# A change to a kernel

A Trainium2 kernel in raw Bass. Each change is traced through the code before it is run; then its result is given, and at the end why.

## The inputs

From the reference program:

~~~python
kernel_name = 'mk_xattn_ffn_d2_seqx_r8_b82d88'
~~~

The reference program's inputs, by name, type and shape:

~~~text
x: float32 [1, 1024, 128]
ctx_1024: float32 [1, 6404, 128]
L0_xattn_ln_m_g: float32 [128]
L0_xattn_ln_m_b: float32 [128]
L0_xattn_ln_l_g: float32 [128]
L0_xattn_ln_l_b: float32 [128]
L0_xattn_Wq: float32 [128, 1024]
L0_xattn_Wkv: float32 [128, 2048]
L0_xattn_Wout: float32 [1024, 128]
L0_ffn_controller: float32 [128, 32, 4]
L0_ffn_f1: float32 [128, 32, 4, 32]
L0_ffn_bias: float32 [32, 4, 32]
L0_ffn_f2: float32 [32, 4, 32, 128]
L1_xattn_w_cq: float32 [128]
L1_xattn_b_cq: float32 []
L1_xattn_w_c: float32 [128]
L1_xattn_b_c: float32 []
L1_xattn_w_q: float32 [128]
L1_xattn_b_q: float32 []
L1_xattn_W_l: float32 [128, 512]
L1_xattn_b_l: float32 [128]
L1_ffn_Wc: float32 [128, 32, 4]
L1_ffn_bc: float32 [32, 4]
L1_ffn_W1: float32 [32, 4, 128, 32]
L1_ffn_b1: float32 [32, 4, 32]
L1_ffn_W2: float32 [32, 4, 128, 32]
L1_ffn_b2: float32 [32, 4, 128]
~~~

## The kernel

This version passes the check below. Parts that the changes do not touch are left out, as marked.

~~~python
import struct
from contextlib import ExitStack
import concourse.bass as bass
from concourse import mybir
F32 = mybir.dt.float32
F16 = mybir.dt.float16
BF16 = mybir.dt.bfloat16
ALU = mybir.AluOpType
ACT = mybir.ActivationFunctionType
AX = mybir.AxisListType
P = 128
TOKENS, CONTEXT, D = 1024, 6404, 128
TOKEN_TILES = TOKENS // P
CTX_TILES = CONTEXT // P
# ... lines 15 to 17 left out
HEADS, DH = 16, 64
INNER = HEADS * DH
KEYS = CONTEXT + TOKENS
FULL_TILES = CTX_TILES + TOKEN_TILES
KEY_TILES = FULL_TILES + 1
LATENT_COL = CTX_TILES * P
BANK = 512
K_CHUNKS = -(-KEYS // BANK)
VCOLS = 2 * DH + 1
HALF = TOKENS // 2
PAIRS = FULL_TILES // 2
UNITS = 2 * (PAIRS + 1)
SCALE = DH ** -0.5
LIFT = 6.931471805599453 / SCALE
# ... lines 32 to 45 left out
class Scope(ExitStack):
# ... lines 47 to 54 left out
    def sem(self, name):
        sem = self.nc.alloc_semaphore(name=f"{self.name}_{name}")
# ... lines 57 to 74 left out
def norm_moments(dve, steps, ns, lo, hi, n=P):
# ... lines 76 to 84 left out
def norm_rstd(dve, steps, ns, lo, hi, turn, n=P):
    var, std, r, a = (t[0:n, lo:hi] for t in (ns.var, ns.std, ns.rstd, ns.a))
    dve.wait_ge(ns.std_ready, turn)
# ... lines 88 to 92 left out
def norm_sqrt(act, ns, lo, hi, turn, n=P):
    act.wait_ge(ns.var_ready, turn)
    act.activation(ns.std[0:n, lo:hi], ns.var[0:n, lo:hi], ACT.Sqrt).then_inc(ns.std_ready, 1)
# ... lines 96 to 101 left out
def stage_prepare(nc, pers, A):
    sc = Scope(nc, "prep", pers.whole)
    with sc:
# ... lines 105 to 110 left out
        NF = 4
        full = sc.sb("full", [P, NF, BANK])
# ... lines 113 to 125 left out
        X, kvh, kvl, ident = pers.X, pers.kvh, pers.kvl, pers.ident
# ... lines 127 to 132 left out
        def _(sp):
            sp.dma_start(X[:, :, :], A["x"][0].rearrange("(t p) d -> p t d", p=P)).then_inc(x_in, 16)
# ... lines 135 to 140 left out
        def _(act):
# ... lines 142 to 147 left out
            for n in range(CL):
                norm_sqrt(act, nk, n * PER, (n + 1) * PER, n + 1)
                if n == CL // 2:
                    act.wait_ge(w_in, 32)
                    act.activation(pers.wk_h[:, :], wkv[:, 0:INNER], ACT.Copy).then_inc(w_high, 1)
                    act.activation(pers.wq_h[:, :], wq[:, :], ACT.Copy).then_inc(w_high, 1)
                    act.activation(pers.wv_h[:, :], wkv[:, INNER:2 * INNER], ACT.Copy).then_inc(w_high, 1)
            norm_sqrt(act, nk, CTX_TILES, CTX_TILES + 1, CL + 1, TAIL)
            act.wait_ge(g_in, 64)
            for c in range(K_CHUNKS):
                act.wait_ge(transposed, c + 1)
                if c >= NF:
                    act.wait_ge(low_ready, c - NF + 1)
                w = width(c)
                parts = []
# ... lines 163 to 170 left out
                for o0, o1, kind in parts:
# ... lines 172 to 175 left out
                    last = act.activation(kvh[:, c * BANK + o0:c * BANK + o1], T[c % NF][:, o0:o1], ACT.Identity,
                                          bias=b, scale=g)
# ... lines 178 to 180 left out
        def _(pool):
# ... lines 182 to 191 left out
        def _(dve):
# ... lines 193 to 238 left out
        def _(pe):
            pe.wait_ge(ident_ready, 1)
            for c in range(K_CHUNKS):
                if c >= NF:
                    pe.wait_ge(high_ready, c - NF + 1)
                for t in tiles_of(c):
                    pe.wait_ge(tile_ready, t + 1)
                    n = TAIL if t == FULL_TILES else P
                    src = ctx[:, t, :] if t < CTX_TILES else lat[:, t - CTX_TILES, :] if t < FULL_TILES else tail[:, :]
                    last = pe.transpose(T[c % NF][:, (t % 4) * P:(t % 4) * P + n], src, ident[0:n, 0:n])
                last.then_inc(transposed, 1)
def stage_attention(nc, pers, A):
    sc = Scope(nc, "att", pers.whole)
    with sc:
        kc = sc.sb("kc", [P, 2, KEY_TILES * P], F16)
        kd = sc.sb("kd", [P, 2, KEY_TILES * P], F16)
        v = sc.sb("v", [P, 2, KEY_TILES, VCOLS], F16)
        qc = sc.sb("qc", [P, 2, TOKENS], F16)
        qd = sc.sb("qd", [P, 2, TOKENS], F16)
        NP, NL = 3, 3
        prob = [sc.sb(f"prob{n}", [P, 2 * BANK]) for n in range(NP)]
# ... lines 260 to 264 left out
        part = sc.sb("part", [P, TOKEN_TILES, K_CHUNKS])
# ... lines 266 to 268 left out
        zeros = sc.sb("zeros", [P, 4 * (DH + 1)], F16)
        warm = sc.sb("warm", [1, 1])
        spare = sc.sb("spare", [P, 10])
        k_high = nc.dram_tensor("k_high", (INNER, KEYS), F16, kind="Internal").ap()
        k_low = nc.dram_tensor("k_low", (INNER, KEYS), F16, kind="Internal").ap()
# ... lines 274 to 282 stand in the diff
        s = {n: sc.sem(n) for n in names}
        (y_ready, y_copied, y_split, constants, filled, scored, exp_done, low_split, high_done, low_done,
         max_scored, max_taken, top_ready, top_spread, top_placed, inverted, normalized, tail_ready,
         v_ready, kd_ready, ident_ready) = (s[n] for n in names)
        kq_out = [sc.sem(f"kq_out{n}") for n in range(NR)]
        v_out = [sc.sem(f"v_out{n}") for n in range(NR)]
        NF = 8
        first_out = [sc.sem(f"first_out{n}") for n in range(NF)]
# ... lines 291 to 321 stand in the diff
            g = n - KQ_TASKS
# ... lines 323 to 331 stand in the diff
            return kc[:, 0, (n - Q_TASKS) * BANK:(n - Q_TASKS) * BANK + twidth(n)]
        block = sc.enter_context(nc.Block())
        @block.sync
        def _(sp):
            def rows(b):
                return slice(b * DH, (b + 1) * DH)
            def write_kq(i, n, high, low, high_out, low_out):
                sp.wait_ge(y_split, i * TASKS + n + 1)
# ... lines 340 to 347 left out
            def write_v(i, n):
                sp.wait_ge(y_split, i * TASKS + n + 1)
# ... lines 350 to 362 left out
            def kq_writes(i, r):
                return OUT0 + 32 * (i - 1) * len(range(r, KQ_TASKS, NR))
            def load_kq(m):
                e = m % 2
                sp.dma_start(kc[0:DH, e, 0:KEYS], k_high[rows(m), :]).then_inc(k_in[e], 16)
# ... lines 368 to 375 stand in the diff
                             v_all[m * P:(m + 1) * P, 0:whole]).then_inc(v_in[e], 16)
                sp.dma_start(v[0:TAIL, e, FULL_TILES, :], v_all[m * P:m * P + TAIL, whole:KEY_TILES * VCOLS])\
                  .then_inc(v_in[e], 16)
            for n in range(KQ_TASKS):
                write_kq(0, n, first_place(n), FIRST_LOW[n % NF], first_high, first_out[n % NF])
            sp.wait_ge(first_high, 16 * KQ_TASKS)
            for r in range(NF):
# ... lines 383 to 400 stand in the diff
                        load_kq(b + 1)
                        if b and not e:
# ... lines 403 to 415 stand in the diff
                            load_v(b + 1)
        @block.gpsimd
        def _(pool):
            def first_low(n):
                pool.wait_ge(y_copied, n + 1)
                full = FIRST_FULL[n % NF]
                if n < KQ_TASKS:
                    w = twidth(n)
                    if n >= NF:
                        pool.wait_ge(first_out[n % NF], 16 * (n // NF))
                    pool.tensor_tensor(FIRST_LOW[n % NF][:, 0:w], full[:, 0:w], first_place(n), op=ALU.subtract)\
                        .then_inc(y_split, 1)
# ... lines 428 to 433 left out
                if w < len(vtiles(n)):
                    last.then_inc(tail_ready, 1)
                    pool.wait_ge(tail_ready, 1)
                    y = full[0:TAIL, w * P:(w + 1) * P].rearrange("p (a d) -> p a d", d=DH)
# ... lines 438 to 444 stand in the diff
            pool.memset(v[:, :, FULL_TILES, :], 0.0).then_inc(filled, 1)
            pool.wait_ge(filled, 2)
            pool.memset(v[0:TAIL, :, FULL_TILES, DH:DH + 1], 1.0).then_inc(v_ready, 1)
            pool.wait_ge(v_ready, 1)
            pool.memset(v[:, :, 0:FULL_TILES, DH:DH + 1], 1.0).then_inc(v_ready, 1)
            for n in range(Q_TASKS, TASKS):
                if n == KQ_TASKS:
                    pool.wait_ge(v_ready, 2)
                first_low(n)
            for r in range(NR):
# ... lines 455 to 461 stand in the diff
                    w = BANK if g % SIDE == PAIRS else 2 * BANK
                    p = prob[g % NP][:, :]
                    if g % SIDE == PAIRS:
                        pool.wait_ge(low_split, SPLIT0 + b * UNITS + g)
                    pool.tensor_tensor(prob_low[g % NL][:, 0:w], p[:, 0:w], p.bitcast(BF16)[:, 1:2 * w:2],
                                       op=ALU.subtract).then_inc(low_split, 1)
# ... lines 468 to 470 left out
        def _(pe):
# ... lines 472 to 487 left out
                    last = pe.matmul(o, tl, wh, start=False, stop=True)
                last.then_inc(y_ready, 1)
            def project(i, n, out):
                if n < KQ_TASKS:
# ... lines 492 to 505 stand in the diff
                pe.wait_ge(top_ready, 2 * m + half + 1)
                for x in range(4):
                    o = Y[:, x * P:(x + 1) * P]
# ... lines 509 to 547 stand in the diff
                    for q in range(4):
                        w = prob_low[g % NL][:, i * BANK + q * P:i * BANK + (q + 1) * P]
                        o = q * (DH + 1)
# ... lines 551 to 612 stand in the diff
            for n in range(4, 4 + SLOTS // 4):
                if n < TASKS:
                    first_task(n)
                for x in (2 * n - 8, 2 * n - 7):
                    first_slot(x)
# ... lines 618 to 620 left out
            for x in range(62, 66):
                first_slot(x)
            pe.wait_ge(kd_ready, 1)
            pe.wait_ge(filled, 1)
            pe.wait_ge(constants, 5)
# ... lines 626 to 639 stand in the diff
                act.wait_ge(y_ready, i * TASKS + n + 1)
                act.activation(dst[:, 0:twidth(n)], src[:, 0:twidth(n)], ACT.Copy).then_inc(y_copied, 1)
            def copy_v(i, n, src):
                r = (n - KQ_TASKS) % NR
                act.wait_ge(y_ready, i * TASKS + n + 1)
                if i == 1 and n < KQ_TASKS + NR:
                    act.wait_ge(v_ready, 2 + NR)
                act.wait_ge(v_out[r], OUT0 + 16 * ((i - 1) * len(range(r, V_TASKS, NR)) + (n - KQ_TASKS) // NR)
# ... lines 648 to 655 left out
            def copy_task(i, n):
                if n < KQ_TASKS:
                    r = n % NR
                    act.wait_ge(kq_out[r], OUT0 + 32 * ((i - 1) * len(range(r, KQ_TASKS, NR)) + n // NR))
                    copy_kq(i, n, Y, stage_h[r])
                else:
# ... lines 662 to 691 stand in the diff
            for n in range(TASKS):
# ... lines 693 to 699 stand in the diff
                else:
                    t0, w = vtiles(n)[0], full_tiles(n)
                    last = act.activation(v[:, :, t0:t0 + w, 0:DH],
                                          src[:, 0:w * P].rearrange("p (t a d) -> p a t d", a=2, d=DH), ACT.Copy)
                    if w < len(vtiles(n)):
                        act.wait_ge(filled, 2)
# ... lines 706 to 709 left out
                    last = act.activation(full[:, 0:w], src[:, 0:w], ACT.Copy)
                    if full_tiles(n) < len(vtiles(n)):
                        last = act.activation(full[0:TAIL, w:w + P], src[0:TAIL, w:w + P], ACT.Copy)
                    last.then_inc(y_copied, 1)
# ... lines 714 to 720 stand in the diff
        def _(dve):
            def split_kq(i, n, high, low):
                dve.wait_ge(y_copied, i * TASKS + n + 1)
                w = twidth(n)
                dve.tensor_tensor(low[:, 0:w], Y[:, 0:w], high[:, 0:w], op=ALU.subtract).then_inc(y_split, 1)
            def split_v(i, n, src):
                r = (n - KQ_TASKS) % NR
                dve.wait_ge(y_copied, i * TASKS + n + 1)
# ... lines 729 to 732 left out
                if w < len(vtiles(n)):
                    y = src[0:TAIL, w * P:(w + 1) * P].rearrange("p (a d) -> p a d", d=DH)
                    last = dve.tensor_tensor(st[0:TAIL, :, w, DH + 1:VCOLS], y, st[0:TAIL, :, w, 0:DH], op=ALU.subtract)
                last.then_inc(y_split, 1)
            def split_task(i, n):
                if n < KQ_TASKS:
# ... lines 739 to 749 stand in the diff
                   .then_inc(top_ready, 1)
            def normalize_half(b, h):
                dve.wait_ge(low_done, LOW0 + b * UNITS + (h + 1) * SIDE)
                sums = O.rearrange("p (j c) -> p j c", c=DH + 1)
                dve.reciprocal(rden[:, :], sums[:, :, DH]).then_inc(inverted, 1)
                dve.wait_ge(inverted, 2 * b + h + 1)
                o = att[:, 4 * h:4 * h + 4, dyn(b * DH, DH)]
# ... lines 757 to 776 stand in the diff
            for r in range(NR):
                dve.memset(spare[:, 4 + r:5 + r], 0.0).then_inc(kq_out[r], OUT0)
                dve.memset(spare[:, 6 + r:7 + r], 0.0).then_inc(v_out[r], OUT0)
            dve.memset(spare[:, 8:9], 0.0).then_inc(constants, 2)
# ... lines 781 to 790 stand in the diff
            for b in range(HEADS):
                head(b, b % 2, b + 1 < HEADS, b // 2 + 1 < HEADS // 2, b // 2)
def stage_attention_out(nc, pers, A):
    sc = Scope(nc, "wout", pers.whole)
    KT = HEADS * DH // P
    with sc:
# ... lines 797 to 799 left out
        Y = [pers.banks[:, 4 + n, 0:D] for n in range(2)]
        w_in, transposed, front_copied, back_copied, multiplied, added = (
            sc.sem(n) for n in ("w_in", "transposed", "front_copied", "back_copied", "multiplied", "added"))
        X, att, ident = pers.X, pers.att, pers.ident
        block = sc.enter_context(nc.Block())
        @block.sync
        def _(sp):
            sp.dma_start(wout[:, :, :], A["wout"].rearrange("(k p) d -> p k d", p=P)).then_inc(w_in, 16)
        @block.tensor
        def _(pe):
# ... lines 810 to 836 left out
        def _(act):
            for j in range(TOKEN_TILES):
                o, i = copy(act, j, 0)
                act.activation(o, i, ACT.Copy).then_inc(front_copied, 1)
        @block.vector
        def _(dve):
# ... lines 843 to 850 left out
def stage_experts(nc, pers, A, name, layer, out=None, ahead=None):
# ... lines 852 to 854 left out
    with sc:
# ... lines 856 to 885 left out
        X, ident = pers.X, pers.ident
        block = sc.enter_context(nc.Block())
        @block.sync
        def _(sp):
# ... lines 890 to 904 left out
            if out is not None:
                view = out[0].rearrange("(t p) d -> p t d", p=P)
                for i in range(2):
                    sp.wait_ge(s["added"], i + 1)
                    sp.dma_start(view[:, 4 * i:4 * i + 4, :], X[:, 4 * i:4 * i + 4, :]).then_inc(s["stored"], 16)
                sp.wait_ge(s["stored"], 32)
        @block.gpsimd
        def _(pool):
# ... lines 913 to 918 left out
        def _(act):
# ... lines 920 to 925 left out
            for i in range(2):
                act.wait_ge(s["transposed"], i + 1)
                act.activation(n_t[:, i * BANK:(i + 1) * BANK], B[i][:, :], ACT.Copy).then_inc(s["copied"], 1)
            act.wait_ge(s["bias_transposed"], 1)
            act.activation(up_bias_t[:, :], B[6][:, 0:EXPERTS], ACT.Copy).then_inc(s["bias_copied"], 1)
            if second:
                for k in range(EXPERTS // W):
                    act.wait_ge(s["down_transposed"], k + 1)
                    act.activation(down[:, 4 * k:4 * k + 4, :], B[6 + k % 2][:, :].rearrange("p (e d) -> p e d", d=D),
                                   ACT.Copy).then_inc(s["down_copied"], 1)
# ... lines 936 to 955 left out
        def _(dve):
# ... lines 957 to 962 left out
            for t in range(TOKEN_TILES):
                normalize(dve, n[:, t, :], X[:, t, :], ns, t).then_inc(s["normalized"], 1)
# ... lines 965 to 969 left out
            for i in range(2):
                dve.wait_ge(s["scored"], i + 1)
                g = slice(i * H, (i + 1) * H)
                bias = control_bias[:, 0:1] if second else 0.0
# ... lines 974 to 1011 left out
        def _(pe):
            for t in range(TOKEN_TILES):
                pe.wait_ge(s["normalized"], t + 1)
# ... lines 1015 to 1018 left out
            for i in range(2):
                pe.wait_ge(s["copied"], i + 1)
                pe.matmul(B[2 + i][:, :], control[:, :], n_t[:, i * BANK:(i + 1) * BANK], start=True, stop=True)\
                  .then_inc(s["scored"], 1)
# ... lines 1023 to 1085 left out
def stage_cross(nc, pers, A):
# ... lines 1087 to 1093 left out
    with sc:
# ... lines 1095 to 1142 left out
        X, ident = pers.X, pers.ident
# ... lines 1144 to 1148 left out
        def rows(t):
            return TAIL if t == CTX_TILES else P
# ... lines 1151 to 1161 left out
        def _(pool):
# ... lines 1163 to 1172 left out
        def _(act):
# ... lines 1174 to 1180 left out
            for i in range(2):
                act.wait_ge(s["transposed"], i + 1)
                act.activation(c_t[:, i * BANK:(i + 1) * BANK], B[i][:, :], ACT.Copy).then_inc(s["copied"], 1)
            act.wait_ge(s["m_ready"], 1)
            act.activation(m_h[:, :], m_t[:, :], ACT.Copy).then_inc(s["m_high"], 1)
            act.wait_ge(pers.ctx_in, 32)
            act.activation(ctx_h[0:TAIL, CTX_TILES, :], tail[:, :], ACT.Copy).then_inc(s["rows_high"], 1)
            for k in range(QC):
                act.wait_ge(s["q_transposed"], k + 1)
                act.activation(q_h[:, k * BANK:k * BANK + width(k)], B[3 + k % 3][:, 0:width(k)], ACT.Copy)\
                   .then_inc(s["q_high"], 1)
                t = slice(4 * k, min(4 * k + 4, CTX_TILES))
                act.activation(ctx_h[:, t, :], ctx[:, t, :], ACT.Copy).then_inc(s["rows_high"], 1)
            act.wait_ge(s["wl_transposed"], 1)
            act.activation(wl_t[:, :, :].rearrange("p k o -> p (k o)"), B[6][:, :], ACT.Copy).then_inc(s["wl_copied"], 1)
# ... lines 1196 to 1215 left out
            act.activation(b_att[:, :], level[:, :], ACT.Exp, bias=neg_all_max[:, 0:1]).then_inc(s["weights_ready"], 1)
# ... lines 1217 to 1220 left out
        def _(dve):
# ... lines 1222 to 1309 left out
        def _(pe):
# ... lines 1311 to 1323 left out
            def score(i, k):
                x = i * QC + k
                if x >= 3:
                    pe.wait_ge(s["stored"], x - 2)
                if i == 0:
                    pe.wait_ge(s["q_split"], k + 1)
                ch, cl = (m[:, i * P:(i + 1) * P] for m in (m_h, m_l))
                r = slice(k * BANK, k * BANK + width(k))
                o = B[x % 3][:, 0:width(k)]
                pe.matmul(o, ch, q_h[:, r], start=True, stop=False)
                pe.matmul(o, ch, q_l[:, r], start=False, stop=False)
                pe.matmul(o, cl, q_h[:, r], start=False, stop=True).then_inc(s["scored"], 1)
# ... lines 1336 to 1363 left out
            for k in range(QC):
                if k >= 3:
                    pe.wait_ge(s["q_split"], k - 2)
                for t in tiles_of(k):
                    n = rows(t)
                    src = ctx[:, t, :] if t < CTX_TILES else tail[:, :]
# ... lines 1370 to 1413 left out
        self.X = sc.sb("X", [P, TOKEN_TILES, D])
        self.ident = sc.sb("ident", [P, P])
        self.banks = sc.ps("banks", [P, 8, BANK])
def for_later_stages(pers, sc):
    pers.ctx = sc.sb("ctx", [P, CTX_TILES, D])
    pers.ctx_tail = sc.sb("ctx_tail", [TAIL, D])
    pers.next_up = sc.sb("next_up", [P, ES, ESIZE])
    pers.next_down = sc.sb("next_down", [P, EXPERTS, SETS * ESIZE])
    pers.ctx_in, pers.next_in = sc.sem("ctx_in"), sc.sem("next_in")
def for_attention(pers, sc):
    pers.kvh = sc.sb("kvh", [P, KEYS], F16)
    pers.kvl = sc.sb("kvl", [P, KEYS], F16)
    pers.wk_h = sc.sb("wk_h", [P, INNER], F16)
    pers.wk_l = sc.sb("wk_l", [P, INNER], F16)
    pers.wq_h = sc.sb("wq_h", [P, INNER], F16)
    pers.wq_l = sc.sb("wq_l", [P, INNER], F16)
    pers.wv_h = sc.sb("wv_h", [P, HEADS * DH], F16)
    pers.wv_l = sc.sb("wv_l", [P, HEADS * DH], F16)
    pers.att = sc.sb("att", [P, TOKEN_TILES, HEADS * DH])
# ... lines 1433 to 1444 left out
        pers = Persistent(whole)
# ... lines 1446 to 1480 left out
~~~

## The check

Each version is built for the chip and then run in the instruction-level simulator with its race detector on. The run must end, and the outputs must be finite and agree with the reference within bounds. A version can fail by a data race, a semaphore race, a deadlock, NaN or inf, wrong values, a read of memory that it has not written, or a refusal by the build. The simulator fills memory that was never written with NaN and refuses most reads of bytes that still belong to an earlier tile.

## Change 1, to the kernel above

~~~diff
--- before.py
+++ after.py
@@ -274,9 +274,9 @@
         q_high = nc.dram_tensor("q_high", (INNER, TOKENS), F16, kind="Internal").ap()
         q_low = nc.dram_tensor("q_low", (INNER, TOKENS), F16, kind="Internal").ap()
         v_all = nc.dram_tensor("v_all", (HEADS * P, KEY_TILES * VCOLS), F16, kind="Internal").ap()
-        S = [pers.banks[:, 2 * n:2 * n + 2, :].rearrange("p b q -> p (b q)") for n in range(2)]
-        X = [pers.banks[:, 4 + n, :] for n in range(2)]
-        Y = pers.banks[:, 6, :]
+        S = [pers.banks[:, n, :] for n in range(3)]
+        X = [pers.banks[:, 3 + n, :] for n in range(4)]
+        Y = X[0]
         O = pers.banks[:, 7, 0:4 * (DH + 1)]
         names = ("y_ready y_copied y_split constants filled scored exp_done low_split high_done low_done "
                  "max_scored max_taken top_ready top_spread top_placed inverted normalized tail_ready v_ready kd_ready ident_ready").split()
@@ -291,31 +291,35 @@
         first_copied, first_high = sc.sem("first_copied"), sc.sem("first_high")
         k_in, q_in, v_in = ([sc.sem(f"{n}_in{e}") for e in range(2)] for n in "kqv")
         kvh, kvl, ident, att = pers.kvh, pers.kvl, pers.ident, pers.att
+        FIRST_BANKS = [S[0], S[1], S[2], X[1]]
         FIRST_FULL = [att[:, n, 0:BANK] for n in range(NF)]
+        parts = part[:, :, :].rearrange("p j c -> p (j c)")
         FIRST_LOW = [att[:, n, BANK:BANK + BANK // 2].bitcast(F16) for n in range(NF)]
         EXP0, HIGH0, LOW0, SPLIT0, NORM0, OUT0 = 2, 3, 3, 3, 1, 32
         MEAN_PAIR = struct.unpack('f', struct.pack('2e', 1.0 / DH, 1.0 / DH))[0]
         SIDE = PAIRS + 1
         LAST = UNITS - 1
         SLOTS = TOKEN_TILES * K_CHUNKS
-        OFFSET = 24
+        PERIODS, OFFSET = UNITS // 2, 12
+        HALF_TILES, HEAD_TILES = 2 * PAIRS + 1, 2 * (2 * PAIRS + 1)
+        WINDOW = SLOTS // PERIODS
         Q_TASKS, KQ_TASKS = 2, 2 + K_CHUNKS
         V_TASKS = -(-KEY_TILES // 4)
         TASKS = KQ_TASKS + V_TASKS
-        TASK_STEP = 3
-        BACK_AT, FRONT_AT = 26, 56
-        EARLY = 2 * (UNITS - OFFSET)
+        BACK_AT, FRONT_AT = 13, 27
+        KQ_AT = sorted([*range(0, PERIODS, 2), 9, 19])
+        V_AT = [w for w in range(22) if w % 3 != 2 and w != BACK_AT]
+        EARLY = WINDOW * (PERIODS - OFFSET)
         FIRST_ORDER = [(j, c) for c in range(K_CHUNKS) for j in range(4)]
         FIRST_ORDER += [(4, c) for c in range(EARLY - len(FIRST_ORDER))]
         def dyn(i, size=1):
             return slice(i, i + size)
         def kwidth(c):
             return min(BANK, KEYS - c * BANK)
-        def task_at(e, g):
-            n = g // TASK_STEP
-            if g % TASK_STEP or n >= (V_TASKS if e else KQ_TASKS):
-                return None
-            return KQ_TASKS + n if e else n
+        def task_at(e, w):
+            if e:
+                return KQ_TASKS + V_AT.index(w) if w in V_AT else None
+            return KQ_AT.index(w) if w in KQ_AT else None
         def twidth(n):
             return BANK if n < Q_TASKS else kwidth(n - Q_TASKS)
         def vtiles(n):
@@ -323,9 +327,18 @@
             return list(range(4 * g, min(4 * g + 4, KEY_TILES)))
         def full_tiles(n):
             return sum(t < FULL_TILES for t in vtiles(n))
-        def slots_at(b, e, g):
-            n = 2 * ((g - OFFSET) % UNITS)
-            return (b, e, n) if g < OFFSET else (b + 1, 1 - e, n)
+        def window_at(b, e, w):
+            k = (w - OFFSET) % PERIODS
+            return (b, e, k) if w < OFFSET else (b + 1, 1 - e, k)
+        def place(b, g, i=0):
+            return b * HEAD_TILES + g // SIDE * HALF_TILES + 2 * (g % SIDE) + i
+        def tiles(g):
+            p = g % SIDE
+            return list(enumerate((2 * p, 2 * p + 1) if p < PAIRS else (FULL_TILES,)))
+        def unit_of(n):
+            b, x = divmod(n, HEAD_TILES)
+            h, y = divmod(x, HALF_TILES)
+            return b, h * SIDE + y // 2, y % 2
         def first_place(n):
             if n < Q_TASKS:
                 return qc[:, 0, n * BANK:(n + 1) * BANK]
@@ -368,8 +381,8 @@
                 sp.dma_start(kc[DH:P, e, 0:KEYS], k_high[rows(m), :]).then_inc(k_in[e], 16)
                 sp.dma_start(qc[0:DH, e, :], q_high[rows(m), :]).then_inc(q_in[e], 16)
                 sp.dma_start(qc[DH:P, e, :], q_low[rows(m), :]).then_inc(q_in[e], 16)
-                sp.dma_start(qd[0:DH, e, :], q_high[rows(m), :]).then_inc(q_in[e], 16)
-                sp.dma_start(kd[0:DH, e, 0:KEYS], k_low[rows(m), :]).then_inc(k_in[e], 16)
+                sp.dma_start(qd[DH:P, e, :], q_high[rows(m), :]).then_inc(q_in[e], 16)
+                sp.dma_start(kd[DH:P, e, 0:KEYS], k_low[rows(m), :]).then_inc(k_in[e], 16)
             def load_v(m):
                 e, whole = m % 2, FULL_TILES * VCOLS
                 sp.dma_start(v[:, e, 0:FULL_TILES, :].rearrange("p t c -> p (t c)"),
@@ -383,18 +396,18 @@
                 sp.wait_ge(first_out[r], 16 * len(range(r, KQ_TASKS, NF)))
             half = KEYS // 2
             sp.dma_start(qc[DH:P, 0, :], q_low[rows(0), :]).then_inc(q_in[0], 16)
-            sp.dma_start(qd[0:DH, 0, 0:HALF], q_high[rows(0), 0:HALF]).then_inc(q_in[0], 16)
-            sp.dma_start(qd[0:DH, 0, HALF:TOKENS], q_high[rows(0), HALF:TOKENS]).then_inc(q_in[0], 16)
+            sp.dma_start(qd[DH:P, 0, 0:HALF], q_high[rows(0), 0:HALF]).then_inc(q_in[0], 16)
+            sp.dma_start(qd[DH:P, 0, HALF:TOKENS], q_high[rows(0), HALF:TOKENS]).then_inc(q_in[0], 16)
             sp.dma_start(kc[DH:P, 0, 0:half], k_high[rows(0), 0:half]).then_inc(k_in[0], 16)
             sp.dma_start(kc[DH:P, 0, half:KEYS], k_high[rows(0), half:KEYS]).then_inc(k_in[0], 16)
-            sp.dma_start(kd[0:DH, 0, 0:KEYS], k_low[rows(0), :]).then_inc(k_in[0], 16)
+            sp.dma_start(kd[DH:P, 0, 0:KEYS], k_low[rows(0), :]).then_inc(k_in[0], 16)
             for b in range(HEADS):
                 i, e = divmod(b, 2)
                 projecting = i + 1 < HEADS // 2
-                for g in range(UNITS):
-                    if g == 0 and b + 1 < HEADS:
+                for w in range(PERIODS):
+                    if w == 0 and b + 1 < HEADS:
                         if b:
-                            sp.wait_ge(scored, b * UNITS)
+                            sp.wait_ge(scored, b * HEAD_TILES)
                         if b and e:
                             for r in range(NR):
                                 sp.wait_ge(kq_out[r], kq_writes(i + 2, r))
@@ -403,13 +416,13 @@
                             sp.wait_ge(low_done, LOW0 + b * UNITS)
                             load_v(b + 1)
                     if projecting:
-                        n = task_at(e, g)
+                        n = task_at(e, w)
                         if n is not None and n < KQ_TASKS:
                             r = n % NR
                             write_kq(i + 1, n, stage_h[r], stage_l[r], kq_out[r], kq_out[r])
                         elif n is not None:
                             write_v(i + 1, n)
-                        if e and g == LAST - 8:
+                        if e and w == V_AT[-1] + 1:
                             for r in range(NR):
                                 sp.wait_ge(v_out[r], v_writes(i + 2, r))
                             sp.wait_ge(low_done, LOW0 + b * UNITS)
@@ -438,7 +451,7 @@
                     last = pool.tensor_tensor(v[0:TAIL, :, FULL_TILES, DH + 1:VCOLS], y,
                                               v[0:TAIL, :, FULL_TILES, 0:DH], op=ALU.subtract)
                 last.then_inc(y_split, 1)
-            pool.memset(kd[DH:P, 1, 0:KEYS].bitcast(F32), MEAN_PAIR).then_inc(filled, 1)
+            pool.memset(kd[0:DH, 1, 0:KEYS].bitcast(F32), MEAN_PAIR).then_inc(filled, 1)
             pool.wait_ge(filled, 1)
             for n in range(Q_TASKS):
                 first_low(n)
@@ -455,7 +468,7 @@
                 pool.memset(stage_v[r][:, :, :, :], 1.0).then_inc(v_ready, 1)
             def head(b):
                 for g in range(UNITS):
-                    pool.wait_ge(exp_done, EXP0 + b * UNITS + g + 1)
+                    pool.wait_ge(exp_done, EXP0 + place(b, g) + len(tiles(g)))
                     pool.wait_ge(low_done, LOW0 + b * UNITS + g - 2)
                     if g % SIDE == 0:
                         pool.wait_ge(low_split, SPLIT0 + b * UNITS + g)
@@ -492,14 +505,17 @@
                     project_kq(i, n, out)
                 else:
                     project_v(i, n, out)
-            def max_slot(m, e, n, turn):
-                j, c = divmod(n, K_CHUNKS)
-                if n == 0:
+            def window(m, e, k, turn):
+                if k == 0:
                     pe.wait_ge(q_in[e], 48 * (turn + 1))
                     pe.wait_ge(k_in[e], 48 * (turn + 1))
-                pe.wait_ge(max_taken, 2 + m * SLOTS + n - 1)
-                pe.matmul(X[n % 2][:, 0:kwidth(c)], qc[:, e, j * P:(j + 1) * P],
-                          kc[:, e, c * BANK:c * BANK + kwidth(c)], start=True, stop=True).then_inc(max_scored, 1)
+                for x in range(WINDOW):
+                    j, c = divmod(WINDOW * k + x, K_CHUNKS)
+                    if x % 2 == 0:
+                        pe.wait_ge(max_taken, 2 + m * SLOTS + WINDOW * (k - 1) + x + 2)
+                    rows, q = (slice(DH, P), qd) if x % 2 else (slice(0, DH), qc)
+                    pe.matmul(X[x][:, 0:kwidth(c)], q[rows, e, j * P:(j + 1) * P],
+                              kc[rows, e, c * BANK:c * BANK + kwidth(c)], start=True, stop=True).then_inc(max_scored, 1)
             def spread_top(m, half):
                 if m == half == 0:
                     pe.wait_ge(ident_ready, 1)
@@ -509,39 +525,39 @@
                     j = 4 * half + x
                     last = pe.matmul(o, top[:, j:j + 1].to_broadcast([P, P]), ident_h[:, :], start=True, stop=True)
                 last.then_inc(top_spread, 1)
-            def tiles(g):
-                p = g % SIDE
-                return list(enumerate((2 * p, 2 * p + 1) if p < PAIRS else (FULL_TILES,)))
-            def score(b, e, g):
-                h, p = divmod(g, SIDE)
-                if p == 0:
+            def score(n):
+                b, g, i = unit_of(n)
+                e, h, t = b % 2, g // SIDE, tiles(g)[i][1]
+                if g % SIDE == 0 and i == 0:
                     pe.wait_ge(top_placed, 2 * b + h + 1)
-                pe.wait_ge(exp_done, EXP0 + b * UNITS + g - 1)
-                q = slice(h * HALF, (h + 1) * HALF)
-                for i, t in tiles(g):
-                    o = S[g % 2][:, i * BANK:(i + 1) * BANK]
-                    pe.matmul(o, kc[:, e, t * P:(t + 1) * P], qc[:, e, q], start=True, stop=False)
-                    last = pe.matmul(o, kd[:, e, t * P:(t + 1) * P], qd[:, e, q], start=False, stop=True)
-                last.then_inc(scored, 1)
+                pe.wait_ge(exp_done, EXP0 + n - 2)
+                q, o = slice(h * HALF, (h + 1) * HALF), S[n % 3]
+                pe.matmul(o, kc[:, e, t * P:(t + 1) * P], qc[:, e, q], start=True, stop=False)
+                pe.matmul(o, kd[:, e, t * P:(t + 1) * P], qd[:, e, q], start=False, stop=True).then_inc(scored, 1)
+            def next_score(b, g, i):
+                n = place(b, g, i) + 3
+                if n < HEADS * HEAD_TILES:
+                    score(n)
+            def clear_sums(b, e, g, turn):
+                if g == 0 and turn:
+                    pe.wait_ge(v_in[e], 32 * turn)
+                elif g == 0:
+                    pe.wait_ge(y_split, TASKS)
+                pe.wait_ge(normalized, NORM0 + 2 * b + g // SIDE)
+                pe.matmul(O, zeros[:, 0:P], zeros[:, :], start=True, stop=False, skip_group_check=True)
             def apply_high(b, e, g, i):
-                pe.wait_ge(exp_done, EXP0 + b * UNITS + g + 1)
-                if g % SIDE == 0:
-                    if g == 0 and i:
-                        pe.wait_ge(v_in[e], 32 * i)
-                    elif g == 0:
-                        pe.wait_ge(y_split, TASKS)
-                    pe.wait_ge(normalized, NORM0 + 2 * b + g // SIDE)
-                    pe.matmul(O, zeros[:, 0:P], zeros[:, :], start=True, stop=False, skip_group_check=True)
-                for x, t in tiles(g):
-                    for q in range(4):
-                        lo = 2 * (x * BANK + q * P)
-                        w = prob[g % NP][:, :].bitcast(BF16)[:, lo + 1:lo + 2 * P:2]
-                        o = q * (DH + 1)
-                        pe.matmul(O[:, o:o + DH + 1], w, v[:, e, t, 0:DH + 1], start=False, stop=False,
-                                  skip_group_check=True)
-                        last = pe.matmul(O[:, o:o + DH], w, v[:, e, t, DH + 1:VCOLS], start=False, stop=False,
-                                         skip_group_check=True)
-                last.then_inc(high_done, 1)
+                pe.wait_ge(exp_done, EXP0 + place(b, g, i) + 1)
+                t = tiles(g)[i][1]
+                for q in range(4):
+                    lo = 2 * (i * BANK + q * P)
+                    w = prob[g % NP][:, :].bitcast(BF16)[:, lo + 1:lo + 2 * P:2]
+                    o = q * (DH + 1)
+                    pe.matmul(O[:, o:o + DH + 1], w, v[:, e, t, 0:DH + 1], start=False, stop=False,
+                              skip_group_check=True)
+                    last = pe.matmul(O[:, o:o + DH], w, v[:, e, t, DH + 1:VCOLS], start=False, stop=False,
+                                     skip_group_check=True)
+                if i + 1 == len(tiles(g)):
+                    last.then_inc(high_done, 1)
             def apply_low(b, e, g):
                 pe.wait_ge(low_split, SPLIT0 + b * UNITS + g + 1)
                 for i, t in tiles(g):
@@ -551,62 +567,75 @@
                         last = pe.matmul(O[:, o:o + DH + 1], w, v[:, e, t, 0:DH + 1], start=False, stop=True,
                                          skip_group_check=True)
                 last.then_inc(low_done, 1)
-            def side_task(b, e, g, with_max, projecting, i):
-                n = task_at(e, g) if projecting else None
+            def side(b, e, w, with_max, projecting, i):
+                n = task_at(e, w) if projecting else None
+                m, _, k = window_at(b, e, w)
                 if n is not None:
-                    if n in (0, KQ_TASKS):
-                        pe.wait_ge(top_placed, 2 * b + 1)
-                    elif g - TASK_STEP < BACK_AT < g:
-                        pe.wait_ge(top_placed, 2 * b + 2)
-                    else:
-                        pe.wait_ge(y_split, (i + 1) * TASKS + n)
+                    pe.wait_ge(max_taken, 2 + m * SLOTS + WINDOW * k + 2)
                     project(i + 1, n, Y)
-                elif g == BACK_AT:
-                    if projecting:
-                        pe.wait_ge(y_split, (i + 1) * TASKS + task_at(e, g - g % TASK_STEP) + 1)
-                    spread_top(b, 1)
-                elif g == FRONT_AT and with_max:
-                    if projecting:
-                        pe.wait_ge(y_split, (i + 1) * TASKS + (TASKS if e else KQ_TASKS))
-                    spread_top(b + 1, 0)
-            def next_score(b, e, g, with_max):
-                if g + 2 < UNITS:
-                    score(b, e, g + 2)
-                elif with_max:
-                    score(b + 1, 1 - e, g + 2 - UNITS)
+                elif w == BACK_AT or (w == FRONT_AT and with_max):
+                    if with_max:
+                        pe.wait_ge(max_taken, 2 + m * SLOTS + WINDOW * k + 2)
+                    spread_top(b if w == BACK_AT else b + 1, 1 if w == BACK_AT else 0)
+            def side_read(b, e, w, projecting, i):
+                n = task_at(e, w) if projecting else None
+                if n is not None:
+                    pe.wait_ge(y_split, (i + 1) * TASKS + n + 1)
+                elif w == BACK_AT:
+                    pe.wait_ge(top_placed, 2 * b + 2)
+                elif w == FRONT_AT:
+                    pe.wait_ge(top_placed, 2 * b + 3)
+            def next_window(b, e, w, with_max, projecting, i):
+                m, me, k = window_at(b, e, w)
+                if with_max or w < OFFSET:
+                    if w:
+                        side_read(b, e, w - 1, projecting, i)
+                    elif b:
+                        side_read(b - 1, 1 - e, PERIODS - 1, projecting if e else True, i if e else i - 1)
+                    window(m, me, k, m // 2)
             def head(b, e, with_max, projecting, i):
                 for g in range(UNITS):
-                    p = g % SIDE
-                    m, me, n = slots_at(b, e, g)
-                    slots = with_max or m is b
-                    if p:
-                        apply_high(b, e, g, i)
-                    if slots:
-                        max_slot(m, me, n, i if m is b else i + e)
+                    p, w = g % SIDE, g // 2
+                    if p == 0:
+                        next_score(b, g, 0)
+                        if g:
+                            apply_low(b, e, g - 2)
+                        elif b:
+                            apply_low(b - 1, 1 - e, LAST - 1)
+                        next_window(b, e, w, with_max, projecting, i)
+                        if g:
+                            apply_low(b, e, g - 1)
+                        elif b:
+                            apply_low(b - 1, 1 - e, LAST)
+                        next_score(b, g, 1)
+                        clear_sums(b, e, g, i)
+                        apply_high(b, e, g, 0)
+                        apply_high(b, e, g, 1)
+                        continue
+                    apply_high(b, e, g, 0)
+                    next_score(b, g, 0)
+                    if g % 2:
+                        side(b, e, w, with_max, projecting, i)
+                    else:
+                        next_window(b, e, w, with_max, projecting, i)
+                    if p < PAIRS:
+                        apply_high(b, e, g, 1)
+                        next_score(b, g, 1)
                     if p >= 2:
                         apply_low(b, e, g - 2)
-                    side_task(b, e, g, with_max, projecting, i)
-                    if slots:
-                        max_slot(m, me, n + 1, i if m is b else i + e)
-                    next_score(b, e, g, with_max)
-                    if p == 0:
-                        apply_high(b, e, g, i)
-                    if p == PAIRS:
-                        apply_low(b, e, g - 1)
-                        apply_low(b, e, g)
             pe.wait_ge(constants, 3)
             pe.matmul(O, zeros[:, 0:P], zeros[:, :], start=True, stop=True).then_inc(high_done, HIGH0)
             pe.matmul(O, zeros[:, 0:P], zeros[:, :], start=True, stop=True).then_inc(low_done, LOW0)
             def first_task(n):
                 if n >= 4:
                     pe.wait_ge(y_copied, n - 3)
-                project(0, n, pers.banks[:, n % 4, :])
+                project(0, n, FIRST_BANKS[n % 4])
             def first_slot(x):
                 j, c = FIRST_ORDER[x]
                 if j == 0:
                     pe.wait_ge(first_copied, Q_TASKS + c + 1)
                 pe.wait_ge(max_taken, 2 + x - 1)
-                pe.matmul(X[x % 2][:, 0:kwidth(c)], qc[0:DH, 0, j * P:(j + 1) * P],
+                pe.matmul(X[2 + x % 2][:, 0:kwidth(c)], qc[0:DH, 0, j * P:(j + 1) * P],
                           kc[0:DH, 0, c * BANK:c * BANK + kwidth(c)], start=True, stop=True).then_inc(max_scored, 1)
             for n in range(4):
                 first_task(n)
@@ -626,14 +655,14 @@
             pe.wait_ge(y_copied, TASKS)
             pe.wait_ge(q_in[0], 48)
             pe.wait_ge(k_in[0], 48)
-            score(0, 0, 0)
-            for x in range(66, 69):
-                first_slot(x)
-            score(0, 0, 1)
-            for x in range(69, EARLY):
-                first_slot(x)
+            for n in range(3):
+                score(n)
+                for x in (66 + 2 * n, 67 + 2 * n):
+                    first_slot(x)
             for b in range(HEADS):
                 head(b, b % 2, b + 1 < HEADS, b // 2 + 1 < HEADS // 2, b // 2)
+            apply_low(HEADS - 1, 1, LAST - 1)
+            apply_low(HEADS - 1, 1, LAST)
         @block.scalar
         def _(act):
             def copy_kq(i, n, src, dst):
@@ -662,30 +691,31 @@
                     copy_v(i, n, Y)
             def place_top(m, e, half):
                 act.wait_ge(top_spread, 2 * m + half + 1)
-                act.activation(qd[DH:P, e, half * HALF:(half + 1) * HALF], Y[DH:P, :], ACT.Copy, scale=-1.0, bias=LIFT)\
+                act.activation(qd[0:DH, e, half * HALF:(half + 1) * HALF], Y[0:DH, :], ACT.Copy, scale=-1.0, bias=LIFT)\
                    .then_inc(top_placed, 1)
-            def exp(b, g):
-                act.wait_ge(scored, b * UNITS + g + 1)
-                act.wait_ge(high_done, HIGH0 + b * UNITS + g - 2)
-                act.wait_ge(low_split, SPLIT0 + b * UNITS + g - 2)
-                if g % SIDE == PAIRS:
-                    o, i = prob[g % NP][:, 0:BANK], S[g % 2][:, 0:BANK]
-                else:
-                    o, i = prob[g % NP][:, :], S[g % 2][:, :]
-                act.activation(o, i, ACT.Exp, scale=SCALE).then_inc(exp_done, 1)
+            def exp(n):
+                b, g, i = unit_of(n)
+                act.wait_ge(scored, n + 1)
+                if i == 0:
+                    act.wait_ge(high_done, HIGH0 + b * UNITS + g - 2)
+                    act.wait_ge(low_split, SPLIT0 + b * UNITS + g - 2)
+                act.activation(prob[g % NP][:, i * BANK:(i + 1) * BANK], S[n % 3], ACT.Exp, scale=SCALE)\
+                   .then_inc(exp_done, 1)
             def head(b, e, with_max, projecting, i):
                 for g in range(UNITS):
-                    if g + 1 < UNITS:
-                        exp(b, g + 1)
-                    elif with_max:
-                        exp(b + 1, 0)
-                    n = task_at(e, g) if projecting else None
-                    if n is not None:
-                        copy_task(i + 1, n)
-                    elif g == BACK_AT:
-                        place_top(b, e, 1)
-                    elif g == FRONT_AT and with_max:
-                        place_top(b + 1, 1 - e, 0)
+                    w = g // 2
+                    for x, _ in tiles(g):
+                        if place(b, g, x) + 3 < HEADS * HEAD_TILES:
+                            exp(place(b, g, x) + 3)
+                        n = task_at(e, w) if projecting else None
+                        if g % 2 == 0 or x:
+                            pass
+                        elif n is not None:
+                            copy_task(i + 1, n)
+                        elif w == BACK_AT:
+                            place_top(b, e, 1)
+                        elif w == FRONT_AT and with_max:
+                            place_top(b + 1, 1 - e, 0)
             act.wait_ge(constants, 1)
             act.activation(warm[:, :], zeros[0:1, 0:1], ACT.Exp).then_inc(exp_done, EXP0)
             act.activation(ident_h[:, :], ident[:, :], ACT.Copy).then_inc(ident_ready, 1)
@@ -693,7 +723,7 @@
                 if n >= NF:
                     act.wait_ge(y_split, n - NF + 1)
                 act.wait_ge(y_ready, n + 1)
-                src, full = pers.banks[:, n % 4, :], FIRST_FULL[n % NF]
+                src, full = FIRST_BANKS[n % 4], FIRST_FULL[n % NF]
                 if n < KQ_TASKS:
                     act.activation(first_place(n), src[:, 0:twidth(n)], ACT.Copy).then_inc(first_copied, 1)
                     act.activation(full[:, 0:twidth(n)], src[:, 0:twidth(n)], ACT.Copy).then_inc(y_copied, 1)
@@ -714,7 +744,8 @@
             place_top(0, 0, 0)
             for r in range(NF):
                 act.wait_ge(first_out[r], 16 * len(range(r, KQ_TASKS, NF)))
-            exp(0, 0)
+            for n in range(3):
+                exp(n)
             for b in range(HEADS):
                 head(b, b % 2, b + 1 < HEADS, b // 2 + 1 < HEADS // 2, b // 2)
         @block.vector
@@ -739,11 +770,16 @@
                     split_kq(i, n, stage_h[n % NR], stage_l[n % NR])
                 else:
                     split_v(i, n, Y)
-            def take(m, n):
-                j, c = divmod(n, K_CHUNKS)
-                dve.wait_ge(max_scored, m * SLOTS + n + 1)
-                dve.tensor_reduce(part[:, j, c:c + 1], X[n % 2][:, 0:kwidth(c)], axis=AX.X, op=ALU.max)\
-                   .then_inc(max_taken, 1)
+            def take(m, k, pair):
+                n = WINDOW * k + 2 * pair
+                dve.wait_ge(max_scored, m * SLOTS + n + 2)
+                if (n + 1) % K_CHUNKS and (n + 2) % K_CHUNKS:
+                    dve.tensor_reduce(parts[:, n:n + 2], pers.banks[:, 3 + 2 * pair:5 + 2 * pair, :], axis=AX.X, op=ALU.max)\
+                       .then_inc(max_taken, 2)
+                else:
+                    for x in range(2):
+                        dve.tensor_reduce(parts[:, n + x:n + x + 1], X[2 * pair + x][:, 0:kwidth((n + x) % K_CHUNKS)],
+                                          axis=AX.X, op=ALU.max).then_inc(max_taken, 1)
             def finish_max(m, half):
                 dve.wait_ge(max_taken, 2 + m * SLOTS + (half + 1) * (SLOTS // 2))
                 dve.tensor_reduce(top[:, 4 * half:4 * half + 4], part[:, 4 * half:4 * half + 4, :], axis=AX.X, op=ALU.max)\
@@ -757,20 +793,18 @@
                 dve.tensor_tensor(o, sums[:, :, 0:DH], spread_columns(rden[:, :], DH), op=ALU.mult)\
                    .then_inc(normalized, 1)
             def head(b, e, with_max, projecting, i):
-                for g in range(UNITS):
-                    m, _, n = slots_at(b, e, g)
-                    slots = with_max or m is b
-                    if slots:
-                        take(m, n)
-                    t = task_at(e, g - 1) if projecting and g else None
-                    if t is not None:
-                        split_task(i + 1, t)
-                    if slots:
-                        take(m, n + 1)
-                        if n + 2 in (SLOTS // 2, SLOTS):
-                            finish_max(m, 0 if n + 2 < SLOTS else 1)
-                    if g % SIDE == PAIRS:
-                        normalize_half(b, g // SIDE)
+                for w in range(PERIODS):
+                    m, _, k = window_at(b, e, w)
+                    if with_max or w < OFFSET:
+                        take(m, k, 0)
+                        take(m, k, 1)
+                        if k + 1 in (PERIODS // 2, PERIODS):
+                            finish_max(m, 0 if k + 1 < PERIODS else 1)
+                    n = task_at(e, w) if projecting else None
+                    if n is not None:
+                        split_task(i + 1, n)
+                    if 2 * w + 2 in (SIDE, UNITS):
+                        normalize_half(b, 2 * w // SIDE)
             dve.memset(zeros[:, :], 0.0).then_inc(constants, 1)
             dve.memset(spare[:, 1:2], 0.0).then_inc(normalized, NORM0)
             dve.memset(spare[:, 2:3], 0.0).then_inc(max_taken, 2)
@@ -781,10 +815,10 @@
             dve.memset(spare[:, 0:1], 0.0).then_inc(low_split, SPLIT0)
             for k in (kc, kd):
                 dve.memset(k[:, :, KEYS:KEY_TILES * P].bitcast(F32), 0.0).then_inc(constants, 1)
-            dve.memset(kd[DH:P, 0, 0:KEYS].bitcast(F32), MEAN_PAIR).then_inc(kd_ready, 1)
+            dve.memset(kd[0:DH, 0, 0:KEYS].bitcast(F32), MEAN_PAIR).then_inc(kd_ready, 1)
             for x, (j, c) in enumerate(FIRST_ORDER):
                 dve.wait_ge(max_scored, x + 1)
-                dve.tensor_reduce(part[:, j, c:c + 1], X[x % 2][:, 0:kwidth(c)], axis=AX.X, op=ALU.max)\
+                dve.tensor_reduce(part[:, j, c:c + 1], X[2 + x % 2][:, 0:kwidth(c)], axis=AX.X, op=ALU.max)\
                    .then_inc(max_taken, 1)
                 if x + 1 == SLOTS // 2:
                     finish_max(0, 0)
~~~

### Trace

1. Hunks in order.
 - PSUM views: S becomes banks 0, 1, 2; X becomes banks 3 to 6; Y becomes X[0], bank 3; O stays in bank 7.
 - Constants: FIRST_BANKS, `parts`, PERIODS, OFFSET 12, tile counts, WINDOW, KQ_AT, V_AT, EARLY; `task_at` now looks tasks up in lists.
 - Helpers `window_at`, `place`, `tiles`, `unit_of`.
 - sync: the qd and kd loads move to partitions 64-127; the loops run over PERIODS; the `scored` wait counts tiles; the V drain sits at `V_AT[-1] + 1`.
 - gpsimd: the MEAN_PAIR fill moves to kd[0:DH]; the `exp_done` wait counts tiles.
 - tensor: `window`, per-tile `score`, `clear_sums`, per-tile `apply_high`, `side`, `side_read`, a new head loop, a final pair of `apply_low`.
 - scalar: per-tile `exp`, `place_top` on partitions 0-63.
 - vector: paired `take`, a head loop by period, FIRST slots in banks 5 and 6.

2. Sizes. CONTEXT 6404 gives CTX_TILES 50; FULL_TILES 58, KEY_TILES 59, KEYS 7428, K_CHUNKS 15, PAIRS 29, SIDE 30, UNITS 60, SLOTS 120. So PERIODS = 30, WINDOW = 4, HALF_TILES = 59, HEAD_TILES = 118. EARLY = 4 * 18 = 72. Head 0's first window has k = (0 - 12) % 30 = 18, slot 72, exactly after the early slots. The counts join.

3. Do the operands still add up in the new partitions? kc holds k_high in both halves, and qc holds q_high over q_low. kd is the mean over k_low, and qd is the negated top over q_high. The two matmuls of `score` therefore give kh*qh + kh*ql + mean*top + kl*qh. In `window`, odd x takes `(slice(DH, P), qd)`: q_high against k_high at rows 64-127, so it is the same product. Its operands are covered by `pe.wait_ge(q_in[e], 48 * (turn + 1))` and the k_in twin, three DMAs each, and for m = 0 by `pe.wait_ge(q_in[0], 48)` and its k_in twin before the first `score`. Odd and even x are different row tiles, but they write X[0] to X[3], four different banks, so the page's rule on row tiles sharing a bank (the Trainium skill, PSUM) is kept.

4. Is X freed before reuse? For k = 18, x = 0 waits max_taken 2 + 68 + 2 = 72, and x = 2 waits 74, which is all 72 early takes. Each wait precedes the pair of matmuls, and `take` adds 2 after reading both banks, or 1 + 1 where a 260-wide chunk is in the pair. The condition `(n + 1) % K_CHUNKS and (n + 2) % K_CHUNKS` sends every pair with a 260-wide chunk, at slots 14, 29, 44 and so on, to the narrow path, so no stale column enters a maximum. Closed.

5. Y shares bank 3 with X[0]. `side` at period w waits max_taken up to the first pair of that window before `project`; the next `window` is preceded by `side_read`, which waits y_split or top_placed. Example w = 13, spread_top(b, 1): `side_read` at w = 14 waits top_placed 2b + 2. The last head has no windows after 12, and `spread_top` there waits top_ready, set at w = 11. Ordered.

6. S rotation: score n waits exp_done 2 + n - 2 = n, which is exp n - 3, the previous reader of that bank. exp n waits scored n + 1. Tile 59 (g = 30) is scored from g = 28, after the g = 27 side spread, so its top_placed wait can be met. O: at g = 30 the low work of 28 and 29 precedes `clear_sums`, which waits normalized; DVE normalizes at w = 14 after its takes, and window 15 needs only takes of window 14. No cycle there.

7. Now the task lists. KQ_AT: 0, 2, ..., 28 is 15 entries, plus 9 and 19, giving 17 = KQ_TASKS. V_AT is `[w for w in range(22) if w % 3 != 2 and w != BACK_AT]`. By hand: 0, 1, 3, 4, 6, 7, 9, 10, 12, 15, 16, 18, 19, 21. The value 13 passes the modulus test but equals BACK_AT. That is 14 entries. V_TASKS = -(-59 // 4) = 15. Does any line run the fifteenth? `task_at(1, w)` gives `KQ_TASKS + V_AT.index(w)`, 17 to 30. Task 31, tiles 56, 57 and 58, is never returned. All four users (PE `side`, ACT head, DVE head, SP) go through `task_at`, so none performs it in the steady loop. The removed version reached n = 14 at g = 42.

8. Consequences, with counts. The first round runs `for n in range(TASKS)`, so y_ready, y_copied and y_split reach 32. Heads 0 and 1 (i = 0) run tasks for i + 1 = 1: 17 + 14 = 31, so each counter stops at 63. Head 2 (i = 1) issues task 0 of round 2: PE's `project` would bring y_ready to 64, while ACT's copy of it does `act.wait_ge(y_ready, i * TASKS + n + 1)` = 65. PE cannot supply the 65th, since the next window first does `side_read`, waiting y_split for 65, which needs ACT's copy. That is a closed cycle.

9. An earlier block is likely. In head 1 at w = 22, SP executes `sp.wait_ge(v_out[r], v_writes(i + 2, r))` before `load_v(2)`. The body of `v_writes` is left out, but `copy_v` counts `16 * (i - 1) * len(range(r, V_TASKS, NR))`. With the NR of 2 that the `spare` columns suggest, r = 0 has 8 groups per round: 32 + 128 = 160 expected, while only 7 writes arrive, 144. SP then stays there, v_in[0] never rises, and PE at head 2 stops in `clear_sums` at `pe.wait_ge(v_in[e], 32 * turn)`. Even if that hidden count were different, step 8 does not rest on it.

10. Could something else fail before head 1's end? The build: the paired `tensor_reduce` reads one PSUM input over two adjacent banks, axis X, into [P, 2] of SBUF, and the page allows VectorE one PSUM tensor input. ACT and PE operands start at partition 0 or 64. `first_slot` uses banks 5 and 6, first tasks use 0, 1, 2 and 4, and the top uses bank 3, so the opening has no shared bank. load_kq waits scored b * 118, all scores of earlier heads; max reads of the replaced slot were issued earlier on PE, whose matmuls complete in program order. Nothing found.

11. Weighing: one certain fault, a missing V task per round, which stalls semaphores that count 32 tasks per round. No race or wrong value is seen ahead of it. The missing tail group of V would be a fault too, but no output is reached. The forecast is a hang around the end of head 1 or the start of head 2.

Verdict before the run: it deadlocks (chance of passing: 3 in 100).

### Result

The version deadlocked.

~~~text
DeadlockException: Deadlock detected!
simulate(): machine quiescent with 7 timeline(s) still parked — deadlock:
  Core 0: SP waits for an instruction of its own.
  Core 0: SP is stuck at I-785 (EventSemaphore, just before kernel.py:388): att_v_out0 (Sem148) is 144 and must be >= 192. SP I-859 (DMACopy, kernel.py:367) would add 16, but comes 52 instructions after this wait, on the same engine; 41 more instructions would add to it.
  Core 0: PL is stuck at I-1894 (EventSemaphore, just before kernel.py:479): att_exp_done (Sem131) is 243 and must be >= 244. ACT I-42128 (Activation, kernel.py:702) would add 1, but ACT is stuck at it; 1646 more instructions would add to it.
  Core 0: PE is stuck at I-9500 (EventSemaphore, just before kernel.py:547): att_v_in0 (Sem164) is 0 and must be >= 32. SP I-786 (DMACopy, kernel.py:388) would add 16, but comes 1 instruction after I-785, where SP is stuck; 13 more instructions would add to it.
  Core 0: ACT is stuck at I-42128 (Activation, kernel.py:702): att_scored (Sem130) is 241 and must be >= 242. PE I-9531 (Matmult, kernel.py:536) would add 1, but comes 27 instructions after I-9500, where PE is stuck; 1646 more instructions would add to it.
  Core 0: DVE is stuck at I-48229 (TensorTensor, kernel.py:756): att_y_copied (Sem126) is 63 and must be >= 65. ACT I-42131 (Activation, kernel.py:670) would add 1, but comes 2 instructions after I-42128, where ACT is stuck; 185 more instructions would add to it.
~~~

## Trying a fix

Steps 7 to 9 found this fault: `V_AT` holds 14 periods for 15 V tasks, so task 31 never runs. SP therefore waits at att_v_out0 144 for 192, `load_v` never starts, and att_v_in0 stays 0, below PE's 32. Admitting period 22 supplies the fifteenth task.

~~~diff
--- before.py
+++ after.py
@@ -309,5 +309,5 @@
         BACK_AT, FRONT_AT = 13, 27
         KQ_AT = sorted([*range(0, PERIODS, 2), 9, 19])
-        V_AT = [w for w in range(22) if w % 3 != 2 and w != BACK_AT]
+        V_AT = [w for w in range(23) if w % 3 != 2 and w != BACK_AT]
         EARLY = WINDOW * (PERIODS - OFFSET)
         FIRST_ORDER = [(j, c) for c in range(K_CHUNKS) for j in range(4)]
~~~

Period 22 passes the modulus test, giving 15 entries. All four engines find task 31 through `task_at`, and the drain moves to period 23, after the last write. Period 22 stays clear of `FRONT_AT` 27, and `side_read` guards bank 3 before window 23. No memory is added. The remaining risk is a race in later heads that the early stop hid, since the new schedule has not yet run past head 2. Chance of passing: 88 in 100.

The patched version passed the check.

The run confirms that period 22 completes the V schedule and that nothing else fails the check; the patched version was not run on a chip. The patch cures the fault and keeps the change, giving up only one period before the V drain and `load_v`. A free earlier period such as 20 is another place, untried. "So task 31 never runs" is too wide: the opening's `for n in range(TASKS)` runs it once.

## Why change 1 failed

The rule comes from the code: a wait must not count increments that the program never issues in time. Before change 1, `task_at` took a task at every `TASK_STEP`-th g and stopped by comparing with `V_TASKS` itself, so sixty units left room for all of them; the hand-made list has no such tie.

The Trainium skill's page on hangs lists unsatisfiable semaphore waits as a cause, so a chip would likely hang too (not run).

The trace in hindsight. The forecast was right, and by the real cause. Step 7 decided it, counting 14 entries against 15 tasks. Step 9 named the blocked wait, PE's stop in `clear_sums`, and the 144 that was reached. Its "32 + 128 = 160 expected" is false: the message demands 192, three DMA increments more than seven writes gave. That figure rested on the left-out `v_writes`, on the `copy_v` expression, whose end is left out, and on a guess of `NR` as 2. Step 8's cycle was not reached: PE stops at g = 0 of head 2, before the first `side`; its count of 63 is confirmed by `y_copied`. Step 6's "window 15 needs only takes of window 14" is too narrow: in even heads that project, period 14 holds a KQ task, so `side_read` also waits `y_split`; DVE issues that split before `normalize_half`, so its "No cycle there" stands. Step 10's "the opening has no shared bank" is too wide: the opening's `score(n)` writes S[0] to S[2], which the first tasks also used; `pe.wait_ge(y_copied, TASKS)` orders the two uses. The fault of the missing tail group of V, named in step 11, is absent from the patched version, which runs the task.

To carry over. When a change replaces a computed schedule by a list of time slots, count the list's entries against the number of tasks, then follow the missing task to every wait that counts it.
